# A change to a kernel

A Trainium2 kernel in Tile for eight cores. Each change is traced through the code before it is run; then its result is given, and at the end why.

## The inputs

From the reference program:

~~~python
kernel_name = 'mk_hybrid_d1_jaxref_r4_1ec242'
~~~

The reference program's inputs, by name, type and shape, before any split over the cores:

~~~text
L0_attn_a_x: bfloat16 [16, 512, 256]
L0_attn_a_w_qkv: bfloat16 [256, 768]
L0_attn_a_b_qkv: bfloat16 [768]
L0_attn_a_w_out: bfloat16 [256, 256]
L0_attn_a_b_out: bfloat16 [256]
L0_attn_b_Wq: bfloat16 [256, 512]
L0_attn_b_bq: bfloat16 [512]
L0_attn_b_Wk: bfloat16 [256, 512]
L0_attn_b_bk: bfloat16 [512]
L0_attn_b_Wv: bfloat16 [256, 512]
L0_attn_b_bv: bfloat16 [512]
L0_attn_b_Wg: bfloat16 [256, 512]
L0_attn_b_bg: bfloat16 [512]
L0_attn_b_Wo: bfloat16 [512, 256]
L0_attn_b_bo: bfloat16 [256]
L0_ffn_Wg: bfloat16 [16, 256]
L0_ffn_bias_corr: bfloat16 [16]
L0_ffn_W1: bfloat16 [16, 128, 256]
L0_ffn_W2: bfloat16 [16, 256, 128]
L0_ffn_Ws1: bfloat16 [256, 256]
L0_ffn_Ws2: bfloat16 [256, 256]
~~~

## The kernel

This version passes the check below.

~~~python
import concourse.bass as bass
import concourse.tile as tile
from concourse import mybir
from concourse.libnrt import PhysicalAddress, get_dma_mask_from_physical, logical_to_physical_core_id
BF = mybir.dt.bfloat16
F32 = mybir.dt.float32
ACTF = mybir.ActivationFunctionType
ALU = mybir.AluOpType
AX = mybir.AxisListType
NB = 2
S = 512
T = 4
D = 256
NH = 16
E = 16
EPS = 1e-5
CWE = 4
LAG = 4
SAFE_LO, SAFE_HI = 1e-20, 1e20
GB = (((0, 0, 256), (1, 128, 128)), ((0, 256, 256), (1, 256, 256), (2, 256, 256), (3, 384, 128)))
LB = (((0, 192, 0), (1, 192, 192)), ((2, 192, 128), (3, 128, 0)))
LO = (0, 256, 640, 512)
PTG = 3 * 7168
BAT = (PTG, 32768)
CWO = 36864
def columns(blocks):
    at, c = {}, 0
    for j, q, n in blocks:
        at[j] = c
        c += n
    return at, c
def input_shard_spec():
    return {"L0_attn_a_x": (("core_a", "core_b", "hbm"), None, None)}
class K:
    def nt(self, pool):
        n = "mm" if pool is self.mm else "acc" if pool is self.accp else "fh"
        return dict(name=n + "ps", tag=n)
def warm(tc, k, rhs, n):
    ps = k.fh.tile([128, 512], F32, name="fhps", tag="fh")
    w = rhs.free_size()
    for _ in range(n):
        tc.nc.tensor.matmul(ps[:, 0:w], lhsT=k.ident[:], rhs=rhs, start=True, stop=True, skip_group_check=True)
def setup(tc, k, ins):
    nc = tc.nc
    c = k.const
    k.pid = nc.sync.partition_id()
    k.xin = c.tile([128, NB, T, D], BF, name="xin")
    wqkv = c.tile([128, 2, 768], BF, name="wqkv")
    xv = ins["L0_attn_a_x"].rearrange("b (t p) d -> b p t d", p=128)
    nc.sync.dma_start(out=k.xin[:, 0], in_=xv[0])
    nc.scalar.dma_start(out=wqkv[:], in_=ins["L0_attn_a_w_qkv"].rearrange("(k p) n -> p k n", p=128))
    nc.sync.dma_start(out=k.xin[:, 1], in_=xv[1])
    k.ident = c.tile([128, 128], BF, name="ident")
    nc.gpsimd.memset(k.ident[:], 0.0)
    nc.gpsimd.affine_select(
        out=k.ident[:], in_=k.ident[:], compare_op=ALU.not_equal, fill=1.0,
        base=0, pattern=[[-1, 128]], channel_multiplier=1,
    )
    k.rl = c.tile([128, 2 * NB, 32], F32, name="rl")
    k.mhalf = c.tile([128, T], F32, name="mhalf")
    nc.gpsimd.memset(k.mhalf[:], -0.5)
    zero = c.tile([128, 512], BF, name="zero")
    nc.vector.memset(zero[:], 0.0)
    warm(tc, k, zero[:], 12)
    k.band = c.tile([128, 192], BF, name="band")
    nc.gpsimd.memset(k.band[:], 1.0)
    nc.gpsimd.affine_select(
        out=k.band[:], in_=k.band[:], compare_op=ALU.is_ge, fill=0.0, base=0,
        pattern=[[1, 192]], channel_multiplier=-1,
    )
    nc.gpsimd.affine_select(
        out=k.band[:], in_=k.band[:], compare_op=ALU.is_ge, fill=0.0, base=64,
        pattern=[[-1, 192]], channel_multiplier=1,
    )
    k.band2 = c.tile([128, 320], BF, name="band2")
    nc.vector.tensor_copy(out=k.band2[:, 0:128], in_=k.band[:, 0:128])
    nc.vector.tensor_copy(out=k.band2[:, 128:320], in_=k.band[:])
    bqkv = ins["L0_attn_a_b_qkv"]
    qkb = c.tile([128, 8], BF, name="qkb")
    nc.vector.memset(qkb[:], 0.0)
    src = bqkv[0:512].rearrange("(qk t g d) -> g d (qk t)", qk=2, t=4, g=4)
    with nc.allow_non_contiguous_dma("small bias"):
        for g in range(4):
            for r in range(2):
                nc.sync.dma_start(out=qkb[32 * g + 16 * r:32 * g + 16 * r + 16, :], in_=src[g])
    k.qkb = c.tile([128, 8], F32, name="qkbf")
    nc.vector.tensor_scalar(out=k.qkb[:, 0:4], in0=qkb[:, 0:4], scalar1=0.125, scalar2=None, op0=ALU.mult)
    nc.vector.tensor_copy(out=k.qkb[:, 4:8], in_=qkb[:, 4:8])
    k.wq = c.tile([128, 2, 512], BF, name="wqpad")
    k.wk = c.tile([128, 2, 512], BF, name="wkpad")
    for kk in range(2):
        for dst, o, sc in ((k.wk, 256, 1.0), (k.wq, 0, 0.125)):
            nc.scalar.activation(
                out=dst[:, kk].rearrange("p (h r d) -> p h r d", r=2, d=16),
                in_=wqkv[:, kk, o:o + 256].rearrange("p (h d) -> p h d", d=16).unsqueeze(2).to_broadcast([128, NH, 2, 16]),
                func=ACTF.Copy, scale=sc,
            )
    k.wv = wqkv
    k.va = [c.tile([128, T, NH, 17], BF, name=f"va{b}") for b in range(NB)]
    for b in range(NB):
        nc.vector.memset(k.va[b][:].rearrange("p t h d -> p (t h) d")[:, :, 16:17], 1.0)
    k.pt = [k.ov.tile([128, 4, 896], BF, name=f"ptl{n}", offset=n * 7168) for n in range(3)]
    for p in k.pt:
        for j in range(3):
            nc.vector.memset(p[:, :, LO[j] + 192:LO[j] + 256], 0.0)
def setup2(tc, k, ins):
    nc = tc.nc
    c = k.const
    bqkv = ins["L0_attn_a_b_qkv"]
    k.lt = c.tile([128, 4, 4], F32, name="ltm")
    nc.gpsimd.memset(k.lt[:], 1.0)
    nc.gpsimd.affine_select(
        out=k.lt[:], in_=k.lt[:], compare_op=ALU.is_gt, fill=0.0, base=0,
        pattern=[[1, 4], [-1, 4]], channel_multiplier=0,
    )
    k.wout = c.tile([128, 2, D], BF, name="wout")
    nc.sync.dma_start(out=k.wout[:], in_=ins["L0_attn_a_w_out"].rearrange("(k p) n -> p k n", p=128))
    boutb = c.tile([128, D], BF, name="boutb")
    nc.sync.dma_start(out=boutb[:], in_=ins["L0_attn_a_b_out"].partition_broadcast(128))
    bvc = c.tile([128, 2], BF, name="bvc")
    with nc.allow_non_contiguous_dma("small bias"):
        nc.sync.dma_start(out=bvc[:], in_=bqkv[512:768].rearrange("(k p) -> p k", p=128))
    bvb = c.tile([128, 2, 128], BF, name="bvb")
    nc.vector.tensor_copy(out=bvb[:], in_=bvc[:].unsqueeze(2).to_broadcast([128, 2, 128]))
    ps = k.fh.tile([128, 512], F32, name="fhps", tag="fh")
    for kk in range(2):
        nc.tensor.matmul(ps[:, 0:D], lhsT=bvb[:, kk, :], rhs=k.wout[:, kk, :], start=kk == 0, stop=kk == 1)
    k.b1 = c.tile([128, D], F32, name="b1")
    nc.vector.tensor_tensor(out=k.b1[:], in0=ps[:, 0:D], in1=boutb[:], op=ALU.add)
    k.res = [k.resp.tile([128, T, D], F32, name=f"resA{b}", tag="x", bufs=5) for b in range(NB)]
    for b in range(NB):
        nc.gpsimd.tensor_tensor(
            out=k.res[b][:], in0=k.xin[:, b],
            in1=k.b1[:].unsqueeze(1).to_broadcast([128, T, D]), op=ALU.add,
        )
    yield
def setup_ffn(tc, k, ins):
    nc = tc.nc
    c = k.const
    k.w1 = c.tile([128, 2, 18 * 128], BF, name="w1T")
    k.w2 = c.tile([128, 18, D], BF, name="w2T")
    k.wg = c.tile([128, 2, E], BF, name="wgT")
    tr = nc.sync.dma_start_transpose
    tr(out=k.wg[:], in_=ins["L0_ffn_Wg"])
    tr(out=k.w1[:, :, 2048:2304], in_=ins["L0_ffn_Ws1"])
    tr(out=k.w1[:, :, 0:2048], in_=ins["L0_ffn_W1"].rearrange("e i h -> (e i) h"))
    tr(out=k.w2[:, 16:18, :], in_=ins["L0_ffn_Ws2"])
    tr(out=k.w2[:, 0:16, :].rearrange("p e h -> p (e h)").unsqueeze(1), in_=ins["L0_ffn_W2"].rearrange("e h i -> (e h) i"))
    ecb = c.tile([128, E], BF, name="ecb")
    nc.sync.dma_start(out=ecb[:], in_=ins["L0_ffn_bias_corr"].partition_broadcast(128))
    k.ecb = c.tile([128, E], F32, name="ecbf")
    nc.vector.tensor_copy(out=k.ecb[:], in_=ecb[:])
def setup_b(tc, k, ins):
    nc = tc.nc
    c = k.const
    wT = {}
    for nm in ("Wq", "Wk"):
        wT[nm] = k.stage.tile([128, 4, 256], BF, name="T" + nm)
        nc.sync.dma_start_transpose(out=wT[nm][:], in_=ins["L0_attn_b_" + nm])
    wn = {}
    for nm in ("Wv", "Wg"):
        wn[nm] = c.tile([128, 2, 512], BF, name="b" + nm)
        nc.sync.dma_start(out=wn[nm][:], in_=ins["L0_attn_b_" + nm].rearrange("(k p) n -> p k n", p=128))
    k.bwv, k.bwg = wn["Wv"], wn["Wg"]
    k.bwo = c.tile([128, 4, D], BF, name="bWo")
    nc.sync.dma_start(out=k.bwo[:], in_=ins["L0_attn_b_Wo"].rearrange("(k p) n -> p k n", p=128))
    cols = k.stage.tile([128, 3, 4], BF, name="bcols")
    with nc.allow_non_contiguous_dma("small bias"):
        for n, nm in enumerate(("bq", "bk", "bg")):
            nc.sync.dma_start(out=cols[:, n, :], in_=ins["L0_attn_b_" + nm].rearrange("(d p) -> p d", p=128))
    k.bg = c.tile([128, 4], F32, name="bbg")
    nc.vector.tensor_scalar(out=k.bg[:], in0=cols[:, 2, :], scalar1=0.5, scalar2=None, op0=ALU.mult)
    k.bv = c.tile([128, 512], BF, name="bbv")
    nc.gpsimd.memset(k.bv[:], 0.0)
    nc.sync.dma_start(out=k.bv[0:1, :], in_=ins["L0_attn_b_bv"].rearrange("(o n) -> o n", o=1))
    bo = c.tile([128, D], BF, name="bbo")
    nc.sync.dma_start(out=bo[:], in_=ins["L0_attn_b_bo"].partition_broadcast(128))
    k.bo = bo
    yield
    k.M = c.tile([128, 2, D], BF, name="bM")
    for m in range(2):
        ps = k.accp.tile([128, 512], F32, name="accps", tag="acc")
        for d in range(4):
            nc.tensor.matmul(
                ps[:, 0:D], lhsT=wT["Wq"][:, d, m * 128:(m + 1) * 128], rhs=wT["Wk"][:, d, :],
                start=d == 0, stop=d == 3,
            )
        nc.vector.tensor_copy(out=k.M[:, m, :], in_=ps[:, 0:D])
        yield
    k.u = c.tile([128, 2], F32, name="bu")
    k.w = c.tile([128, 2, 128], BF, name="bw")
    k.c0 = c.tile([128, 1], F32, name="bc0")
    bqb = k.stage.tile([128, 4, 128], BF, name="bqb")
    nc.vector.tensor_copy(out=bqb[:], in_=cols[:, 0, :].unsqueeze(2).to_broadcast([128, 4, 128]))
    for dst, nm, bcol in ((k.u, "Wk", 0), (k.w, "Wq", 1)):
        for m in range(2):
            ps = k.accp.tile([128, 512], F32, name="accps", tag="acc")
            for d in range(4):
                nc.tensor.matmul(ps[:, 0:1], lhsT=wT[nm][:, d, m * 128:(m + 1) * 128], rhs=cols[:, bcol, d:d + 1], start=d == 0, stop=d == 3)
            if nm == "Wk":
                nc.vector.tensor_copy(out=dst[:, m:m + 1], in_=ps[:, 0:1])
            else:
                nc.vector.tensor_copy(out=dst[:, m, :], in_=ps[:, 0:1].to_broadcast([128, 128]))
    ps = k.accp.tile([128, 512], F32, name="accps", tag="acc")
    for d in range(4):
        nc.tensor.matmul(ps[:, 0:1], lhsT=bqb[:, d, :], rhs=cols[:, 1, d:d + 1], start=d == 0, stop=d == 3)
    nc.vector.tensor_copy(out=k.c0[:], in_=ps[:, 0:1])
    k.ones = c.tile([128, 128], BF, name="ones")
    nc.gpsimd.memset(k.ones[:], 1.0)
    k.row0 = c.tile([128, 128], BF, name="row0")
    nc.gpsimd.memset(k.row0[:], 0.0)
    nc.gpsimd.memset(k.row0[0:1, :], 1.0)
    k.cmask = c.tile([128, 128], BF, name="cmask")
    nc.gpsimd.memset(k.cmask[:], 0.0)
    nc.gpsimd.affine_select(
        out=k.cmask[:], in_=k.cmask[:], compare_op=ALU.is_ge, fill=-1e30, base=0,
        pattern=[[-1, 128]], channel_multiplier=1,
    )
def layernorm(tc, k, src, h, hT, dve=False, pool=None):
    nc = tc.nc
    pool = pool or k.mm
    nt = src.shape[1]
    st = k.small.tile([128, nt, 6], F32, name="lnst")
    mv = k.small.tile([128, nt, 2], F32, name="lnmv")
    for t in range(nt):
        nc.vector.bn_stats(out=st[:, t, :], in_=src[:, t, :])
        nc.vector.bn_aggr(out=mv[:, t, :], in_=st[:, t, :])
    ve = k.small.tile([128, nt], F32, name="lnve")
    nc.gpsimd.tensor_scalar(out=ve[:], in0=mv[:, :, 1], scalar1=EPS, scalar2=None, op0=ALU.add)
    rs = k.small.tile([128, nt], F32, name="lnrs")
    nc.gpsimd.tensor_tensor(out=rs[:], in0=ve[:], in1=k.mhalf[:, 0:nt], op=ALU.pow)
    ps = pool.tile([128, 2, nt * 128], BF, **k.nt(pool))
    for t in range(nt):
        nc.vector.tensor_scalar(
            out=h[:, t, :], in0=src[:, t, :], scalar1=mv[:, t, 0:1], scalar2=rs[:, t:t + 1],
            op0=ALU.subtract, op1=ALU.mult,
        )
        for kk in range(2):
            nc.tensor.transpose(ps[:, kk, t * 128:(t + 1) * 128], h[:, t, kk * 128:(kk + 1) * 128], k.ident[:])
    (nc.vector.tensor_copy if dve else nc.scalar.copy)(out=hT, in_=ps[:])
def attn_a_qkv(tc, k, b):
    nc = tc.nc
    early = k.accp if b else k.mm
    h = k.act.tile([128, T, D], BF, name="h")
    hT = k.act.tile([128, 2, 512], BF, name="hT")
    layernorm(tc, k, k.xin[:, b], h, hT[:], dve=b > 0, pool=early)
    yield
    qT = k.act.tile([128, 4, 512], BF, name="qT", tag="a4b")
    kT = k.act.tile([128, 4, 512], BF, name="kT", tag="a4a")
    va = k.va[b]
    for hg in range(4):
        for dst, w, n in ((kT, k.wk, 4), (qT, k.wq, 0)):
            ps = early.tile([128, 512], F32, **k.nt(early))
            for kk in range(2):
                nc.tensor.matmul(
                    ps[:], lhsT=w[:, kk, hg * 128:(hg + 1) * 128], rhs=hT[:, kk, :], start=kk == 0, stop=kk == 1
                )
            bias = k.qkb[:, n + hg:n + hg + 1]
            if n:
                nc.vector.tensor_scalar(out=dst[:, hg, :], in0=ps[:], scalar1=bias, scalar2=None, op0=ALU.add)
            else:
                nc.scalar.activation(out=dst[:, hg, :], in_=ps[:], func=ACTF.Identity, bias=bias)
        yield
        if hg == 0:
            for t2 in range(2):
                ps = early.tile([128, 2, D], F32, **k.nt(early))
                for t in range(2):
                    for kk in range(2):
                        tt = t2 * 2 + t
                        nc.tensor.matmul(
                            ps[:, t, :], lhsT=hT[:, kk, tt * 128:(tt + 1) * 128], rhs=k.wv[:, kk, 512:768],
                            start=kk == 0, stop=kk == 1,
                        )
                nc.vector.tensor_copy(
                    out=va[:, 2 * t2:2 * t2 + 2, :, 0:16], in_=ps[:].rearrange("p t (h d) -> p t h d", d=16)
                )
            yield
    return qT, kT
def attn_a_out(tc, k, hf, cx, res, x1):
    nc = tc.nc
    cps = k.mm.tile([128, 2, 256], BF, name="mmps", tag="mm")
    for i in range(2):
        for kk in range(2):
            nc.tensor.transpose(cps[:, kk, i * 128:(i + 1) * 128], cx[:, i, kk * 128:(kk + 1) * 128], k.ident[:])
    cT = k.act.tile([128, 2, 256], BF, name="cT")
    nc.scalar.copy(out=cT[:], in_=cps[:])
    ps = k.mm.tile([128, 2, D], F32, name="mmps", tag="mm")
    for t in range(2):
        for kk in range(2):
            nc.tensor.matmul(
                ps[:, t, :], lhsT=cT[:, kk, t * 128:(t + 1) * 128], rhs=k.wout[:, kk, :],
                start=kk == 0, stop=kk == 1,
            )
    sl = slice(2 * hf, 2 * hf + 2)
    nc.vector.tensor_tensor(out=x1[:, sl, :], in0=ps[:], in1=res[:, sl, :], op=ALU.add)
def attn_a(tc, k, b, hf, qk, x1):
    nc = tc.nc
    qT, kT = qk.out
    va = k.va[b]
    cx = k.act.tile([128, 2, D], BF, name="cx")
    pt = {}
    def scores(hg):
        if hg:
            banks = (LB[hf],)
            dst = k.pt[hg - 1]
        else:
            at, w = columns(GB[hf])
            banks = [[(j, n, at[j]) for j, q, n in GB[hf]]]
            if w > 512:
                banks = [banks[0][0:2], banks[0][2:]]
            dst = k.ov.tile([128, 4, w], BF, name="ptg", tag="ptg", bufs=2, offset=PTG)
        pt[hg] = dst
        for bank in banks:
            c0 = min(o for _, _, o in bank)
            w = sum(n for _, n, _ in bank)
            for hp in range(2):
                ps2 = [k.mm.tile([128, 512], F32, name="mmps", tag="mm") for _ in range(2)]
                for j, n, o in bank:
                    q = max(j * 128, hf * 256) if hg == 0 else j * 128
                    for hh in range(2):
                        g = hp * 2 + hh
                        r = slice(32 * g, 32 * g + 32)
                        nc.tensor.matmul(
                            ps2[hh][:, o - c0:o - c0 + n], lhsT=kT[r, hg, j * 128:(j + 1) * 128],
                            rhs=qT[r, hg, q:q + n], start=True, stop=True,
                            tile_position=(32 * g, 0),
                        )
                for hh in range(2):
                    g, ps = hp * 2 + hh, ps2[hh]
                    if hg == 0:
                        nc.scalar.activation(out=dst[:, g, c0:c0 + w], in_=ps[:, 0:w], func=ACTF.Exp)
                    elif hf == 0:
                        nc.scalar.activation(
                            out=dst[:, g, 0:512].rearrange("p (j n) -> p j n", j=2)[:, :, 0:192],
                            in_=ps[:, 0:384].rearrange("p (j n) -> p j n", j=2), func=ACTF.Exp,
                        )
                    else:
                        nc.scalar.activation(out=dst[:, g, 512:832], in_=ps[:, 0:320], func=ACTF.Exp)
                yield
        if hg == 0:
            for j in (2 * hf, 2 * hf + 1):
                v = dst[:, :, at[j]:at[j] + 128]
                nc.gpsimd.affine_select(
                    out=v, in_=v, compare_op=ALU.is_ge, fill=0.0, base=0,
                    pattern=[[0, 4], [1, 128]], channel_multiplier=-1,
                )
        elif hf == 0:
            for g2 in range(2):
                v = dst[:, 2 * g2:2 * g2 + 2, 0:512].rearrange("p h (j n) -> p h j n", j=2)[:, :, :, 0:192]
                nc.vector.tensor_tensor(
                    out=v, in0=v, in1=k.band[:].unsqueeze(1).unsqueeze(1).to_broadcast([128, 2, 2, 192]), op=ALU.mult
                )
        else:
            eng = nc.gpsimd if hg == 2 else nc.vector
            v = dst[:, :, 512:832]
            eng.tensor_tensor(
                out=v, in0=v, in1=k.band2[:].unsqueeze(1).to_broadcast([128, 4, 320]), op=ALU.mult
            )
    def values(hgs):
        ps = k.mm.tile([128, 512], F32, name="mmps", tag="mm")
        for n, hg in enumerate(hgs):
            for i2 in range(2):
                i = 2 * hf + i2
                for g in range(4):
                    if hg:
                        cols = [(i, LO[i])] + ([(i - 1, LO[i - 1] + 128)] if i else [])
                    else:
                        at, _ = columns(GB[hf])
                        cols = [(j, at[j] + i * 128 - max(j * 128, hf * 256)) for j in range(i + 1)]
                    c0 = ((n * 4 + g) * 2 + i2) * 17
                    for m, (j, o) in enumerate(cols):
                        nc.tensor.matmul(
                            ps[:, c0:c0 + 17], lhsT=pt[hg][:, g, o:o + 128], rhs=va[:, j, 4 * hg + g, :],
                            start=m == 0, stop=m == len(cols) - 1,
                        )
        nh = 4 * len(hgs)
        pv = ps[:, 0:nh * 34].rearrange("p (h i d) -> p h i d", i=2, d=17)
        rl = k.rl[:, 2 * b + hf, 8 * hgs[0]:8 * hgs[0] + 2 * nh].rearrange("p (h i d) -> p h i d", i=2, d=1)
        nc.vector.reciprocal(out=rl, in_=pv[:, :, :, 16:17])
        h0 = 4 * hgs[0]
        nc.vector.tensor_tensor(
            out=cx[:, :, h0 * 16:(h0 + nh) * 16].rearrange("p i (h d) -> p h i d", d=16),
            in0=pv[:, :, :, 0:16], in1=rl.to_broadcast([128, nh, 2, 16]), op=ALU.mult,
        )
    yield from scores(0)
    yield from scores(1)
    yield from scores(2)
    values((0, 1))
    yield
    yield from scores(3)
    values((2, 3))
    yield
    attn_a_out(tc, k, hf, cx, k.res[b], x1)
def unsafe_rows(tc, k):
    nc = tc.nc
    rl = k.rl[:].rearrange("p u c -> p (u c)")
    ge = k.small.tile([128, 64 * NB], F32, name="flge", tag="rrp")
    cnt = k.small.tile([128, 1], F32, name="flcnt")
    nc.vector.tensor_scalar(out=ge[:], in0=rl, scalar1=SAFE_LO, scalar2=None, op0=ALU.is_ge)
    nc.vector.scalar_tensor_tensor(
        out=ge[:], in0=rl, scalar=SAFE_HI, in1=ge[:], op0=ALU.is_le, op1=ALU.mult, accum_out=cnt[:])
    cb = k.small.tile([128, 1], BF, name="flcb")
    nc.vector.tensor_copy(out=cb[:], in_=cnt[:])
    ps = k.mm.tile([128, 512], F32, name="mmps", tag="mm")
    nc.tensor.matmul(ps[:, 0:1], lhsT=k.ones[:], rhs=cb[:], start=True, stop=True)
    k.flag = k.const.tile([128, 2], BF, name="flag")
    nc.vector.tensor_scalar(
        out=k.flag[:], in0=ps[:, 0:1].to_broadcast([128, 2]), scalar1=128 * 64 * NB - 0.5, scalar2=None, op0=ALU.is_lt)
def attn_a_safe(tc, k, b, hf, qk, res, x1):
    nc = tc.nc
    qT, kT = qk
    va = k.va[b]
    cx = k.act.tile([128, 2, D], BF, name="cx")
    for i2 in range(2):
        i = 2 * hf + i2
        n = (i + 1) * 128
        for hd in range(NH):
            hg, g = divmod(hd, 4)
            r = slice(32 * g, 32 * g + 32)
            ps = k.mm.tile([128, 512], F32, name="mmps", tag="mm")
            nc.tensor.matmul(
                ps[:, 0:n], lhsT=qT[r, hg, i * 128:(i + 1) * 128], rhs=kT[r, hg, 0:n],
                start=True, stop=True, tile_position=(32 * g, 0),
            )
            sc = k.ov.tile([128, 512], F32, name="safes", tag="safes", bufs=2, offset=0)
            nc.vector.tensor_copy(out=sc[:, 0:n], in_=ps[:, 0:n])
            nc.gpsimd.affine_select(
                out=sc[:, 0:n], in_=sc[:, 0:n], compare_op=ALU.is_ge, fill=-3e38, base=i * 128,
                pattern=[[-1, n]], channel_multiplier=1,
            )
            if hg:
                nc.gpsimd.affine_select(
                    out=sc[:, 0:n], in_=sc[:, 0:n], compare_op=ALU.is_ge, fill=-3e38, base=64 - i * 128,
                    pattern=[[1, n]], channel_multiplier=-1,
                )
            nm = k.small.tile([128, 1], F32, name="safem")
            nc.vector.tensor_reduce(out=nm[:], in_=sc[:, 0:n], axis=AX.X, op=ALU.max)
            nc.vector.tensor_scalar(out=nm[:], in0=nm[:], scalar1=-1.0, scalar2=None, op0=ALU.mult)
            pe = k.ov.tile([128, 512], BF, name="safep", tag="safep", bufs=2, offset=4096)
            l = k.small.tile([128, 1], F32, name="safel")
            nc.scalar.activation(out=pe[:, 0:n], in_=sc[:, 0:n], func=ACTF.Exp, bias=nm[:], accum_out=l[:])
            nc.vector.reciprocal(out=l[:], in_=l[:])
            pt = k.mm.tile([128, 512], BF, name="mmps", tag="mm")
            for j in range(i + 1):
                nc.tensor.transpose(pt[:, j * 128:(j + 1) * 128], pe[:, j * 128:(j + 1) * 128], k.ident[:])
            pT = k.ov.tile([128, 512], BF, name="safet", tag="safet", bufs=2, offset=6144)
            nc.vector.tensor_copy(out=pT[:, 0:n], in_=pt[:, 0:n])
            av = k.mm.tile([128, 512], F32, name="mmps", tag="mm")
            for j in range(i + 1):
                nc.tensor.matmul(
                    av[:, 0:16], lhsT=pT[:, j * 128:(j + 1) * 128], rhs=va[:, j, hd, 0:16], start=j == 0, stop=j == i)
            nc.vector.tensor_scalar(
                out=cx[:, i2, hd * 16:(hd + 1) * 16], in0=av[:, 0:16], scalar1=l[:], scalar2=None, op0=ALU.mult)
    attn_a_out(tc, k, hf, cx, res, x1)
def safe_program(tc, k):
    nc = tc.nc
    for b in range(NB):
        qk = Job(attn_a_qkv(tc, k, b), 1).finish()
        res = k.resp.tile([128, T, D], F32, name="resS", tag="x", bufs=5)
        nc.gpsimd.tensor_tensor(
            out=res[:], in0=k.xin[:, b], in1=k.b1[:].unsqueeze(1).to_broadcast([128, T, D]), op=ALU.add)
        x1 = k.resp.tile([128, T, D], F32, name="x1S", tag="x", bufs=5)
        for hf in range(2):
            attn_a_safe(tc, k, b, hf, qk, res, x1)
        x2 = k.resp.tile([128, T, D], F32, name="x2S", tag="x", bufs=5)
        pre = ffn_pre(tc, k, x1, (0, 4))
        for hf in range(2):
            Job(ffn(tc, k, x1, hf, pre[hf], y=x2), 1).finish()
        st = StateB(k, b, x2)
        for hf in range(2):
            Job(attn_b(tc, k, st, hf), 1).finish()
        pre = ffn_pre(tc, k, st.x3, (0, 4))
        for hf in range(2):
            def sink(y):
                every = k.ov.tile([128, 8, 2 * D], BF, name="everyS", tag="everyS", bufs=1, offset=8192)
                with tc.collective(replica_groups=[list(range(8))], shared_outs=[every[:]], sems=1) as cc:
                    inc = cc.remote_dma_broadcast_einops(
                        every[:], y[:].rearrange("p t d -> p (t d)"), remote_sem=cc.sems[0], repeat="R p f -> S p R f")
                    cc.wait_inc(cc.sems[0], inc, acquire=[every[:]])
                o = k.out.rearrange("(r b) (h t p) d -> b h t p r d", b=2, h=2, p=128)[b, hf]
                for t in range(2):
                    nc.sync.dma_start(out=o[t], in_=every[:, :, t * D:(t + 1) * D])
            Job(ffn(tc, k, st.x3, hf, pre[hf], sink=sink), 1).finish()
def router(tc, k, hT, T, pool, pe=False):
    nc = tc.nc
    v = nc.vector
    sm = k.small
    ps = pool.tile([128, 512], F32, **k.nt(pool))
    for t in range(T):
        for kk in range(2):
            nc.tensor.matmul(
                ps[:, t * E:(t + 1) * E], lhsT=hT[:, kk, t * 128:(t + 1) * 128], rhs=k.wg[:, kk, :],
                start=kk == 0, stop=kk == 1,
            )
    s = sm.tile([128, T, E], F32, name="rs")
    nc.scalar.activation(out=s[:].rearrange("p t e -> p (t e)"), in_=ps[:, 0:T * E], func=ACTF.Exp, scale=-1.0)
    v.tensor_scalar(out=s[:], in0=s[:], scalar1=1.0, scalar2=None, op0=ALU.add)
    v.reciprocal(out=s[:], in_=s[:])
    c = sm.tile([128, T, E], F32, name="rc")
    v.tensor_tensor(out=c[:], in0=s[:], in1=k.ecb[:].unsqueeze(1).to_broadcast([128, T, E]), op=ALU.add)
    c4 = c[:].rearrange("p t (g x) -> p (t g) x", x=4)
    pr = sm.tile([128, T * 4, 6], F32, name="rpr")
    v.tensor_tensor(out=pr[:, :, 0:3], in0=c4[:, :, 0:3], in1=c4[:, :, 1:4], op=ALU.add)
    v.tensor_tensor(out=pr[:, :, 3:5], in0=c4[:, :, 0:2], in1=c4[:, :, 2:4], op=ALU.add)
    v.tensor_tensor(out=pr[:, :, 5:6], in0=c4[:, :, 0:1], in1=c4[:, :, 3:4], op=ALU.add)
    gs = sm.tile([128, T, 4], F32, name="rgs")
    v.tensor_reduce(out=gs[:].rearrange("p t g -> p (t g)"), in_=pr[:], axis=AX.X, op=ALU.max)
    ga = gs[:].unsqueeze(3).to_broadcast([128, T, 4, 4])
    gb = gs[:].unsqueeze(2).to_broadcast([128, T, 4, 4])
    ls = sm.tile([128, T, 4, 8], F32, name="rls")
    v.tensor_tensor(out=ls[:, :, :, 4:8], in0=gb, in1=ga, op=ALU.is_equal)
    v.tensor_tensor(out=ls[:, :, :, 0:4], in0=gb, in1=ga, op=ALU.is_gt)
    v.tensor_tensor(out=ls[:, :, :, 4:8], in0=ls[:, :, :, 4:8], in1=k.lt[:].unsqueeze(1).to_broadcast([128, T, 4, 4]), op=ALU.mult)
    gm = sm.tile([128, T * 4], F32, name="rgm")
    v.tensor_reduce(out=gm[:], in_=ls[:].rearrange("p t a b -> p (t a) b"), axis=AX.X, op=ALU.add)
    arr = sm.tile([128, T, 20], F32, name="rarr")
    v.memset(arr[:, :, 16:20], -3e38)
    v.scalar_tensor_tensor(
        out=arr[:, :, 0:16].rearrange("p t (g x) -> p t g x", x=4),
        in0=gm[:].rearrange("p (t g) -> p t g", g=4).unsqueeze(3).to_broadcast([128, T, 4, 4]), scalar=1.5,
        in1=c[:].rearrange("p t (g x) -> p t g x", x=4), op0=ALU.is_lt, op1=ALU.mult,
    )
    m8 = sm.tile([128, T, 8], F32, name="rm8")
    for t in range(T):
        v.max(out=m8[:, t, :], in_=arr[:, t, 0:16])
    v.memset(m8[:, :, 4:8], -3e38)
    rp = sm.tile([128, T, 20], F32, name="rrp")
    for t in range(T):
        v.match_replace(out=rp[:, t, :], in_to_replace=m8[:, t, :], in_values=arr[:, t, :], imm_value=1e30)
    w = sm.tile([128, T, E], F32, name="rw")
    sw = sm.tile([128, T], F32, name="rsw")
    for t in range(T):
        v.scalar_tensor_tensor(
            out=w[:, t, :], in0=rp[:, t, 0:16], scalar=1e29, in1=s[:, t, :], op0=ALU.is_ge, op1=ALU.mult,
            accum_out=sw[:, t:t + 1],
        )
    v.tensor_scalar(out=sw[:], in0=sw[:], scalar1=1e-20, scalar2=0.4, op0=ALU.add, op1=ALU.mult)
    v.reciprocal(out=sw[:], in_=sw[:])
    cw = (k.const if pe else sm).tile([128, T, E], BF, name="rcwp" if pe else "rcw")
    v.tensor_tensor(out=cw[:], in0=w[:], in1=sw[:].unsqueeze(2).to_broadcast([128, T, E]), op=ALU.mult)
    if pe:
        return cw
    for t in range(T):
        nc.tensor.matmul(ps[0:E, t * 128:(t + 1) * 128], lhsT=cw[:, t, :], rhs=k.ident[:], start=True, stop=True)
    cwT = sm.tile([16, T * 128], BF, name="rcwT")
    v.tensor_copy(out=cwT[:], in_=ps[0:E, 0:T * 128])
    dr = k.dram.tile([16, T * 128], BF, name="cwd")
    nc.sync.dma_start(out=dr[:], in_=cwT[:])
    ne = CWE * 4 // T
    out = []
    for q in range(E // ne):
        cwb = k.ov.tile([128, ne, T * 128], BF, name="cwb", tag="cwb", bufs=6, offset=CWO)
        k.lastcw = nc.sync.dma_start(
            out=cwb[:].rearrange("p e t -> p (e t)"),
            in_=dr[ne * q:ne * (q + 1), :].rearrange("e t -> (e t)").partition_broadcast(128),
        )
        out.append(cwb)
    return out
def ffn_pre(tc, k, x, tiles, pool=None, pe=False):
    nc = tc.nc
    t0, nt = tiles
    with tc.high_priority():
        h = k.act.tile([128, nt, D], BF, name="hf")
        hT = k.act.tile([128, 2, nt * 128], BF, name="hTf", bufs=3)
        layernorm(tc, k, x[:, t0:t0 + nt, :], h, hT[:], pool=pool)
        cwb = router(tc, k, hT, nt, pool or k.mm, pe)
    ne = CWE * 4 // nt
    def half(n):
        q0 = n * 256
        def weights(ep):
            if pe:
                ps = k.mm.tile([128, 2, 256], F32, name="mmps", tag="mm")
                for e in range(2):
                    for t in range(2):
                        nc.tensor.matmul(
                            ps[:, e, t * 128:(t + 1) * 128],
                            lhsT=cwb[:, 2 * n + t, 2 * ep + e:2 * ep + e + 1].to_broadcast([128, 128]),
                            rhs=k.ident[:], start=True, stop=True,
                        )
                return ps[:]
            q, e0 = divmod(2 * ep, ne)
            return cwb[q][:, e0:e0 + 2, q0:q0 + 256]
        return hT[:, :, q0:q0 + 256], weights
    return [half(n) for n in range(nt // 2)]
def ffn(tc, k, x, hf, pre, y=None, sink=None, last=False):
    nc = tc.nc
    hT, weights = pre
    order = [8] + list(range(8))
    acc = k.accp.tile([128, 2, D], F32, name="accps", tag="acc")
    hid = {}
    def up(n):
        ep = order[n]
        r = hid[n] = k.hid.tile([128, 2, 256], BF, name="hr")
        ps = k.fh.tile([128, 2, 256], F32, name="fhps", tag="fh")
        for e in range(2):
            for kk in range(2):
                nc.tensor.matmul(
                    ps[:, e], lhsT=k.w1[:, kk, (ep * 2 + e) * 128:(ep * 2 + e + 1) * 128], rhs=hT[:, kk], start=kk == 0, stop=kk == 1
                )
        nc.scalar.activation(out=r[:], in_=ps[:], func=ACTF.Relu)
        if n % 4 == 3:
            nc.scalar.activation(out=r[:], in_=r[:], func=ACTF.Square)
        else:
            eng = nc.gpsimd if n % 3 == 2 else nc.vector
            eng.tensor_tensor(out=r[:], in0=r[:], in1=r[:], op=ALU.mult)
    def down(n, ts=(0, 1)):
        ep, r = order[n], hid[n]
        if ep != 8 and 0 in ts:
            nc.vector.tensor_tensor(out=r[:], in0=r[:], in1=weights(ep), op=ALU.mult)
        for t in ts:
            for e in range(2):
                nc.tensor.matmul(
                    acc[:, t, :], lhsT=r[:, e, t * 128:(t + 1) * 128],
                    rhs=k.w2[:, ep * 2 + e, :],
                    start=(n == 0 and e == 0 and t == 0), stop=(n == 8 and e == 1),
                    skip_group_check=True,
                )
    if last:
        for n in range(9 + LAG):
            if n < 9:
                up(n)
            if n >= LAG:
                down(n - LAG, (0,))
            yield
        for t in range(2):
            if t:
                for n in range(9):
                    down(n, (1,))
            yh = k.resp.tile([128, D], BF, name="yt", tag="xo", bufs=4)
            nc.vector.tensor_tensor(out=yh[:], in0=acc[:, t, :], in1=x[:, 2 * hf + t, :], op=ALU.add)
            sink(t, yh)
        return
    for n in range(9 + LAG):
        if n < 9:
            up(n)
        if n >= LAG:
            down(n - LAG)
        yield
    sl = slice(2 * hf, 2 * hf + 2)
    if sink is None:
        nc.vector.tensor_tensor(out=y[:, sl, :], in0=acc[:], in1=x[:, sl, :], op=ALU.add)
    else:
        yh = k.resp.tile([128, 2, D], BF, name="yh", tag="xo", bufs=4)
        nc.vector.tensor_tensor(out=yh[:], in0=acc[:], in1=x[:, sl, :], op=ALU.add)
        sink(yh)
class StateB:
    def __init__(self, k, b, x):
        self.x = x
        self.h = k.act.tile([128, T, D], BF, name="bh", tag="h")
        self.hT = k.act.tile([128, 2, 512], BF, name="bhT", tag="hT")
        self.qp = k.act.tile([128, 2, 512], BF, name="qp", tag="a4a")
        self.rT = k.act.tile([128, 512], BF, name="brT")
        self.at = k.ov.tile([128, 4, 512], BF, name=f"bat{b}", offset=BAT[b])
        self.xb = k.resp.tile([128, T, D], F32, name="xb", tag="x", bufs=5)
        self.x3 = k.resp.tile([128, T, D], F32, name="x3", tag="x", bufs=5)
def attn_b(tc, k, s, hf):
    nc = tc.nc
    t0, c0 = 2 * hf, 256 * hf
    cs = slice(c0, c0 + 256)
    ts_ = slice(t0, t0 + 2)
    layernorm(tc, k, s.x[:, ts_, :], s.h[:, ts_, :], s.hT[:, :, cs])
    hT, qp, at = s.hT, s.qp, s.at
    yield
    nc.gpsimd.tensor_tensor(
        out=s.xb[:, ts_, :], in0=s.x[:, ts_, :], in1=k.bo[:].unsqueeze(1).to_broadcast([128, 2, D]), op=ALU.add)
    ps = k.mm.tile([128, 2, 256], F32, name="mmps", tag="mm")
    for m in range(2):
        for kk in range(2):
            nc.tensor.matmul(ps[:, m], lhsT=k.M[:, kk, m * 128:(m + 1) * 128], rhs=hT[:, kk, cs], start=kk == 0, stop=kk == 1)
    for m in range(2):
        nc.scalar.activation(out=qp[:, m, cs], in_=ps[:, m], func=ACTF.Identity, bias=k.u[:, m:m + 1])
    ps = k.mm.tile([128, 512], F32, name="mmps", tag="mm")
    for kk in range(2):
        nc.tensor.matmul(ps[:, 0:256], lhsT=k.w[:, kk, :], rhs=hT[:, kk, cs], start=kk == 0, stop=kk == 1)
    nc.vector.tensor_scalar(out=s.rT[:, cs], in0=ps[:, 0:256], scalar1=k.c0[:], scalar2=None, op0=ALU.add)
    yield
    ps = k.mm.tile([128, 2, 128], F32, name="mmps", tag="mm")
    nc.tensor.matmul(ps[:], lhsT=k.ident[:], rhs=k.cmask[:].unsqueeze(1).to_broadcast([128, 2, 128]),
                     start=True, stop=False, skip_group_check=True)
    for i in range(2):
        sl = slice(c0 + i * 128, c0 + (i + 1) * 128)
        for kk in range(2):
            nc.tensor.matmul(ps[:, i, :], lhsT=qp[:, kk, sl], rhs=hT[:, kk, sl], start=False, stop=kk == 1, skip_group_check=True)
    nm = k.small.tile([128, 2], F32, name="bnm")
    nc.vector.tensor_reduce(out=nm[:], in_=ps[:], axis=AX.X, op=ALU.max)
    sc = 512 ** -0.5
    nc.vector.tensor_scalar(out=nm[:], in0=nm[:], scalar1=-sc, scalar2=None, op0=ALU.mult)
    pe = k.act.tile([128, 2, 128], BF, name="bpe")
    sm = k.small.tile([128, 2], F32, name="bsm")
    for i in range(2):
        nc.scalar.activation(out=pe[:, i, :], in_=ps[:, i, :], func=ACTF.Exp, bias=nm[:, i:i + 1], scale=sc, accum_out=sm[:, i:i + 1])
    nc.vector.reciprocal(out=sm[:], in_=sm[:])
    nc.vector.tensor_tensor(out=pe[:], in0=pe[:], in1=sm[:].unsqueeze(2).to_broadcast([128, 2, 128]), op=ALU.mult)
    for bank in (((0, 128, 128),),) if hf == 0 else (((0, 256, 256), (1, 256, 256)), ((2, 384, 128),)):
        ps = k.mm.tile([128, 512], F32, name="mmps", tag="mm")
        o = 0
        for j, q, n in bank:
            for kk in range(2):
                nc.tensor.matmul(ps[:, o:o + n], lhsT=hT[:, kk, j * 128:(j + 1) * 128], rhs=qp[:, kk, q:q + n],
                                 start=kk == 0, stop=False)
            nc.tensor.matmul(ps[:, o:o + n], lhsT=k.row0[:], rhs=s.rT[:, q:q + n], start=False, stop=True)
            o += n
        j, q, n = bank[0]
        nc.vector.tensor_copy(
            out=at[:, j:j + len(bank), q:q + n], in_=ps[:, 0:o].rearrange("p (j n) -> p j n", j=len(bank)))
    yield
    pt = k.mm.tile([128, 2, 128], BF, name="mmps", tag="mm")
    for i in range(2):
        nc.tensor.transpose(pt[:, i, :], pe[:, i, :], k.ident[:])
    for i in range(2):
        nc.vector.tensor_copy(out=at[:, t0 + i, c0 + i * 128:c0 + (i + 1) * 128], in_=pt[:, i, :])
    yield
    parts = [(j, max(c0, j * 128) - c0) for j in range(t0 + 2)]
    ps = k.mm.tile([128, 2, 256], F32, name="mmps", tag="mm")
    for m in range(2):
        for j, o in parts:
            nc.tensor.matmul(ps[:, m, o:256], lhsT=s.h[:, j, m * 128:(m + 1) * 128], rhs=at[:, j, c0 + o:c0 + 256],
                             start=j == 0 and m == 0, stop=j == t0 + 1, skip_group_check=True)
    g = k.act.tile([128, 2, 256], BF, name="bgT")
    nc.scalar.mul(out=g[:], in_=ps[:], mul=0.5)
    ps = k.mm.tile([128, 512], F32, name="mmps", tag="mm")
    for j, o in parts:
        nc.tensor.matmul(ps[:, o:256], lhsT=k.ones[:], rhs=at[:, j, c0 + o:c0 + 256],
                         start=j == 0, stop=j == t0 + 1, skip_group_check=True)
    rsum = k.act.tile([128, 256], BF, name="brs")
    nc.scalar.mul(out=rsum[:], in_=ps[:, 0:256], mul=0.5)
    yield
    th = k.act.tile([128, 4, 256], BF, name="bth", tag="a4b")
    oT = k.act.tile([128, 4, 256], BF, name="boT", tag="a4b")
    for d2 in range(2):
        ps = k.mm.tile([128, 2, 256], F32, name="mmps", tag="mm")
        for d in range(2):
            ds = slice((2 * d2 + d) * 128, (2 * d2 + d + 1) * 128)
            for kk in range(2):
                nc.tensor.matmul(ps[:, d], lhsT=k.bwg[:, kk, ds], rhs=hT[:, kk, cs], start=kk == 0, stop=kk == 1)
        for d in range(2):
            dd = 2 * d2 + d
            nc.scalar.activation(out=th[:, dd, :], in_=ps[:, d], func=ACTF.Tanh, bias=k.bg[:, dd:dd + 1], scale=0.5)
        ps = k.mm.tile([128, 2, 256], F32, name="mmps", tag="mm")
        for d in range(2):
            ds = slice((2 * d2 + d) * 128, (2 * d2 + d + 1) * 128)
            for kk in range(2):
                nc.tensor.matmul(ps[:, d], lhsT=k.bwv[:, kk, ds], rhs=g[:, kk, :], start=kk == 0, stop=False)
            nc.tensor.matmul(ps[:, d], lhsT=k.bv[:, ds], rhs=rsum[:], start=False, stop=True)
        nc.vector.scalar_tensor_tensor(
            out=oT[:, 2 * d2:2 * d2 + 2, :], in0=th[:, 2 * d2:2 * d2 + 2, :], scalar=1.0, in1=ps[:], op0=ALU.add, op1=ALU.mult)
        yield
    ps = k.mm.tile([128, 2, D], F32, name="mmps", tag="mm")
    for t in range(2):
        for d in range(4):
            nc.tensor.matmul(ps[:, t, :], lhsT=oT[:, d, t * 128:(t + 1) * 128], rhs=k.bwo[:, d, :], start=d == 0, stop=d == 3)
    nc.vector.tensor_tensor(out=s.x3[:, ts_, :], in0=ps[:], in1=s.xb[:, ts_, :], op=ALU.add)
def send(tc, k, cc, n, y):
    for arm in tc.SwitchCoreId([mybir.EngineType.Pool], n=128):
        rank = arm.logical % 8
        phys = logical_to_physical_core_id(arm.logical - rank, arm.node_id_4)
        to = PhysicalAddress.from_phys(phys, node_id=arm.node_id_4)
        cc.remote_dma(
            k.every[n][:, rank, :], y, remote_sem=cc.sems[n], pid=to.pnc, routing_id=to.rid,
            dma_engine_mask=get_dma_mask_from_physical(arm.pa.phys, phys),
        )
        if rank == 0:
            inc = sum(
                get_dma_mask_from_physical(logical_to_physical_core_id(arm.logical + r, arm.node_id_4), phys).bit_count()
                for r in range(8)
            )
            cc.wait_inc(cc.sems[n], inc, acquire=[k.every[n][:]])
def store(tc, k, n):
    nc = tc.nc
    unit = min(n, 3)
    tiles = (0, 1) if n < 3 else (n - 3,)
    o = k.out.rearrange("(r b) (h t p) d -> b h t p r d", b=2, h=2, p=128)[unit // 2, unit % 2]
    with tc.If(k.pid == 0):
        for i, t in enumerate(tiles):
            for rh in range(2):
                nc.sync.dma_start(
                    out=o[t, :, 4 * rh:4 * rh + 4, :],
                    in_=k.every[n][:, 4 * rh:4 * rh + 4, i * D:(i + 1) * D],
                )
class Job:
    def __init__(self, gen, steps):
        self.gen, self.steps, self.n, self.done, self.out = gen, steps, 0, False, None
    def step(self, n=1):
        for _ in range(n):
            if self.done:
                return
            try:
                next(self.gen)
                self.n += 1
            except StopIteration as e:
                self.done, self.out = True, e.value
    def finish(self):
        while not self.done:
            self.step()
        return self.out
def weave(*jobs, until=lambda: False):
    while not until() and not all(j.done for j in jobs):
        min((j for j in jobs if not j.done), key=lambda j: j.n / j.steps).step()
def kernel(tc, ins, outs):
    nc = tc.nc
    ins = {n: t[tuple(slice(None) for _ in t.shape)] for n, t in ins.items()}
    out = outs[0][tuple(slice(None) for _ in outs[0].shape)]
    k = K()
    from contextlib import ExitStack
    with ExitStack() as es:
        P = lambda **a: es.enter_context(tc.tile_pool(**a))
        k.const = P(name="const", bufs=1)
        k.ov = P(name="ov", bufs=1)
        k.stage = P(name="stage", bufs=1)
        k.act = P(name="act", bufs=2)
        k.small = P(name="small", bufs=2)
        k.resp = P(name="resp", bufs=2)
        k.hid = P(name="hid", bufs=11)
        k.dram = P(name="dramp", bufs=2, space=bass.MemoryType.DRAM)
        k.mm = P(name="mm", bufs=4, space=bass.MemoryType.PSUM)
        k.fh = P(name="fh", bufs=2, space=bass.MemoryType.PSUM)
        k.accp = P(name="accp", bufs=2, space=bass.MemoryType.PSUM)
        def run(gen):
            return Job(gen, 1).finish()
        setup(tc, k, ins)
        a0 = Job(attn_a_qkv(tc, k, 0), 6)
        a0.step(2)
        run(setup2(tc, k, ins))
        a0.finish()
        x1 = [k.resp.tile([128, T, D], F32, name=f"x1{b}", tag="x", bufs=5) for b in range(NB)]
        x2 = [None, None]
        setup_ffn(tc, k, ins)
        a1 = Job(attn_a_qkv(tc, k, 1), 6)
        sb = Job(setup_b(tc, k, ins), 4)
        sb.step()
        at = [[Job(attn_a(tc, k, b, hf, q, x1[b]), 10) for hf in range(2)] for b, q in enumerate((a0, a1))]
        weave(at[0][0], a1, until=lambda: at[0][0].n == 9)
        at[0][1].step(4)
        at[0][0].finish()
        pre = ffn_pre(tc, k, x1[0], (0, 2), k.fh)
        weave(at[0][1], a1, until=lambda: at[0][1].n == 8)
        a1.finish()
        weave(at[0][1], sb, until=lambda: at[0][1].n == 11)
        sb.finish()
        at[1][0].step(2)
        at[0][1].finish()
        pre += ffn_pre(tc, k, x1[0], (2, 2), k.fh)
        x2[0] = k.resp.tile([128, T, D], F32, name="x20", tag="x", bufs=5)
        f0 = [Job(ffn(tc, k, x1[0], hf, pre[hf], y=x2[0]), 14) for hf in range(2)]
        at[1][0].step(2)
        weave(at[1][0], f0[0], until=lambda: at[1][0].n >= 9)
        at[1][1].step(4)
        weave(at[1][0], f0[0])
        pre = ffn_pre(tc, k, x1[1], (0, 2), k.fh)
        weave(at[1][1], f0[1], until=lambda: at[1][1].done)
        s0 = StateB(k, 0, x2[0])
        b0 = Job(attn_b(tc, k, s0, 0), 8)
        weave(b0, f0[1])
        pre += ffn_pre(tc, k, x1[1], (2, 2))
        run(attn_b(tc, k, s0, 1))
        x2[1] = k.resp.tile([128, T, D], F32, name="x21", tag="x", bufs=5)
        for hf in range(2):
            run(ffn(tc, k, x1[1], hf, pre[hf], y=x2[1]))
        pre0 = ffn_pre(tc, k, s0.x3, (0, 4))
        k.out = out
        k.every = [
            k.ov.tile([128, 8, w * D], BF, name=f"every{n}", offset=o)
            for n, (w, o) in enumerate(((2, 0), (2, 8192), (2, 16384), (1, 24576), (1, 28672)))
        ]
        flat = lambda y: y[:].rearrange("p t d -> p (t d)")
        s1 = StateB(k, 1, x2[1])
        unsafe_rows(tc, k)
        flags = k.const.tile([128, 8, 2], BF, name="flags")
        with tc.collective(replica_groups=[list(range(8))], shared_outs=[e[:] for e in k.every] + [flags[:]], sems=6) as cc:
            inc = cc.remote_dma_broadcast_einops(flags[:], k.flag[:], remote_sem=cc.sems[5], repeat="R p f -> S p R f")
            cc.wait_inc(cc.sems[5], inc, acquire=[flags[:]])
            with tc.high_priority():
                run(attn_b(tc, k, s1, 0))
            pre1 = ffn_pre(tc, k, s1.x3, (0, 2))
            with tc.high_priority():
                run(attn_b(tc, k, s1, 1))
            pre1 += ffn_pre(tc, k, s1.x3, (2, 2), pe=True)
            run(ffn(tc, k, s0.x3, 0, pre0[0], sink=lambda y: send(tc, k, cc, 0, flat(y))))
            run(ffn(tc, k, s0.x3, 1, pre0[1], sink=lambda y: send(tc, k, cc, 1, flat(y))))
            run(ffn(tc, k, s1.x3, 0, pre1[0], sink=lambda y: send(tc, k, cc, 2, flat(y))))
            with tc.issue_after(k.lastcw.ins):
                for n in range(3):
                    store(tc, k, n)
            run(ffn(tc, k, s1.x3, 1, pre1[1], last=True, sink=lambda t, y: send(tc, k, cc, 3 + t, y[:])))
        store(tc, k, 3)
        store(tc, k, 4)
        fs = k.small.tile([1, 1], mybir.dt.int32, name="flsum")
        nc.vector.tensor_reduce(out=fs[:], in_=flags[0:1, :, 0], axis=AX.X, op=ALU.max)
        bad = nc.values_load(fs[0:1, 0:1], min_val=0, max_val=1)
        with tc.If(bad > 0):
            safe_program(tc, k)
~~~

## The check

Each version is built for the chip and then run in the instruction-level simulator with its race detector on. The run must end, and the outputs must be finite and agree with the reference within bounds. A version can fail by a data race, a semaphore race, a deadlock, NaN or inf, wrong values, a read of memory that it has not written, or a refusal by the build. The simulator fills memory that was never written with NaN and refuses most reads of bytes that still belong to an earlier tile. Tile gives a tile its slot at its first write; tiles of one tag take their slots in the order in which the code first writes them, while other ready work may be reordered; a deadlock over slots is found when the kernel is built. The race detector takes semaphore waits and drains, with what follows from them, as order. Queue order serves between TensorE's matmuls and transposes, except in the row-tile case below; on another engine it does not order a compute instruction's write after an earlier compute instruction's read, whatever the distance. It also counts as data races, when nothing orders them, two engines on one PSUM bank and 32-partition quadrant, reads included; two matmuls from different row tiles of one tiling mode into one bank and quadrant; and two Pool instructions in which different Q7 cores both read or both write the same 16 partitions, the cores being counted from each operand's start partition. A wait on an engine's compute instruction covers its earlier compute instructions. Most reads of SBUF or PSUM bytes last written under another tensor's name are refused, padding included.

## Change 1, to the kernel above

~~~diff
--- before.py
+++ after.py
@@ -842,15 +842,11 @@
         pre += ffn_pre(tc, k, x1[0], (2, 2), k.fh)
         x2[0] = k.resp.tile([128, T, D], F32, name="x20", tag="x", bufs=5)
         f0 = [Job(ffn(tc, k, x1[0], hf, pre[hf], y=x2[0]), 14) for hf in range(2)]
-        at[1][0].step(2)
-        weave(at[1][0], f0[0], until=lambda: at[1][0].n >= 9)
-        at[1][1].step(4)
         weave(at[1][0], f0[0])
         pre = ffn_pre(tc, k, x1[1], (0, 2), k.fh)
-        weave(at[1][1], f0[1], until=lambda: at[1][1].done)
         s0 = StateB(k, 0, x2[0])
         b0 = Job(attn_b(tc, k, s0, 0), 8)
-        weave(b0, f0[1])
+        weave(at[1][1], f0[1], b0)
         pre += ffn_pre(tc, k, x1[1], (2, 2))
         run(attn_b(tc, k, s0, 1))
         x2[1] = k.resp.tile([128, T, D], F32, name="x21", tag="x", bufs=5)
~~~

### Trace

1. Hunk, line by line.
 - `at[1][0].step(2)`, the weave up to `n >= 9` and `at[1][1].step(4)` are removed. `weave(at[1][0], f0[0])` now runs both whole: `mm`, `fh` and `acc` PSUM tags, `ptg` and `x1[1]`.
 - The separate weave of `at[1][1]` with `f0[1]` up to `at[1][1].done` is removed.
 - `weave(b0, f0[1])` becomes `weave(at[1][1], f0[1], b0)`. Batch 0's second attention and batch 1's last half of the first attention are now interleaved. Shared tags: `mm` (4 slots); `a4a`, `a4b`, `h`, `hT` (`act`, 2 slots); `x` (`resp`, 5 slots); `ov` offsets.

2. Does `b0` read data not yet traced as written? `attn_b(..., 0)` reads `s.x[:, 0:2]`, that is `x2[0]` tiles 0 and 1, which `f0[0]` writes through `nc.vector.tensor_tensor(out=y[:, sl, :], ...)`. `weave(at[1][0], f0[0])` has no `until`, so `f0[0]` ends before the new weave. `f0[1]` writes tiles 2 and 3 only. `x1[1]` tiles 0:2, for `ffn_pre(tc, k, x1[1], (0, 2), k.fh)`, are written at the end of `at[1][0]`, also finished. The data order holds.

3. Yields per job. `at[1][1]` has hf=1. `columns(GB[1])` gives 256+256+256+128 = 896 > 512, so `scores(0)` has two banks and 4 yields; `scores(1)` 2, `scores(2)` 2, `values((0, 1))` 1, `scores(3)` 2, `values((2, 3))` 1. That is 12 yields, paced as 10. Steps 10 and 11 hold the score matmuls of `scores(3)`. `f0[1]` has 13 yields, paced as 14. `b0` has 7 yields, paced as 8: layernorm, qp/rT, scores, transposes, g/rsum, d2=0, d2=1, then a last step with the output matmuls.

4. `weave` steps the least `j.n / j.steps`, ties going to list order (at, f, b). First trips: at 1, f 1, b 1 (0.125), f 2, at 2 (0.2), b 2 (0.25), f 3, at 3, f 4, b 3 (0.375).
 Middle: f 5, at 4, f 6, b 4 (0.5), at 5, f 7, at 6 (0.6), f 8, b 5 (0.625), f 9, at 7 (0.7), b 6 (0.75).
 Last: f 10, at 8 (0.8), f 11, b 7 (0.875), f 12, at 9 (0.9), f 13, then b at 0.875 runs its last step before at at 0.9 takes step 10. Thus `b0` is wholly traced before `scores(3)` of `at[1][1]`.

5. Which slots do `b0`'s `act` tiles need? `a4a`: kT of a0, kT of a1, then `qp`; `qp` takes a0's slot, whose readers `at[0][*]` are done. `h` and `hT` likewise reuse a0's slots. These close, because `at[0][1].finish()` is earlier.

6. `a4b`: `qT` of a0, `qT` of a1, then `th = k.act.tile(..., tag="a4b")` and `oT = k.act.tile(..., tag="a4b")`. `k.act = P(name="act", bufs=2)`. `th` takes a0's slot. `oT` then needs another slot: `th` cannot give its own up, as `in0=th[:, 2 * d2:2 * d2 + 2, :]` is read by the very instruction that writes `oT`. The only other slot is a1's `qT`, which is released after all its readers, the last being `rhs=qT[r, hg, q:q + n]` with hg = 3 in `at[1][1]` steps 10 and 11.

7. Can the scheduler move those score matmuls ahead of the `oT` write? They write new `mm` tiles (`ps2`), and tiles of one tag get their first write in code order. Before them in code stands `b0`'s final `ps = k.mm.tile([128, 2, D], ...)`, first written by `nc.tensor.matmul(ps[:, t, :], lhsT=oT[:, d, ...], ...)`. That needs `oT` written.
 The circle: `oT` first write → release of a1's `qT` → `scores(3)` matmuls → their `mm` first writes → `b0`'s final `mm` first write → `oT`. No free `mm` slot breaks it, since it rests on first-write order and not on slot count. In the old order `at[1][1].done` preceded `b0`, so the last `qT` reader came first.

8. Remaining places. `bat0` lies at 21504..25600, over the first `ptg` slot (21504..28672). Which slot `at[1][1]`'s `ptg` gets is not settled by the printed lines; at worst this adds another wait. `accps` and `hr` belong to `f0[1]` alone here and close.

9. Weighing: the circle in step 7 stands on every schedule that keeps first-write order within a tag, and it is met while the kernel is built, before any simulated value or race. The forecast is a slot deadlock over `a4b` and `mm`.

Verdict before the run: it deadlocks (chance of passing: 4 in 100).

### Result

The version deadlocked.

~~~text
concourse.bass_interp.DeadlockException: Deadlock detected!
Tile rarr_2383 (needed by I-2384, InstMemset from kernel.py::517) is waiting for a slot of tag 'rarr' (without tag= or offset=, a tile's tag is its name) of pool 'small' (bufs=2); all of that tag's slots are held by rarr_1718, rarr_2163.
Tile every0_2203 (needed by I-2227, InstRemoteDMABroadcastHostgenTriggerAnt from kernel.py::865) is waiting for a slot of tag 'offset=0 bytes=8192 bufs=1 align_bytes=32' of pool 'ov' (bufs=1); live tiles on the bytes of that tag's free slots: ptl1_187.
Tile every1_2204 (needed by I-2227, InstRemoteDMABroadcastHostgenTriggerAnt from kernel.py::865) is waiting for a slot of tag 'offset=8192 bytes=8192 bufs=1 align_bytes=32' of pool 'ov' (bufs=1); live tiles on the bytes of that tag's free slots: ptl1_187, ptl2_188.
Tile every2_2205 (needed by I-2227, InstRemoteDMABroadcastHostgenTriggerAnt from kernel.py::865) is waiting for a slot of tag 'offset=16384 bytes=8192 bufs=1 align_bytes=32' of pool 'ov' (bufs=1); live tiles on the bytes of that tag's free slots: bat0_1263, ptl2_188.
Tile every3_2206 (needed by I-2227, InstRemoteDMABroadcastHostgenTriggerAnt from kernel.py::865) is waiting for a slot of tag 'offset=24576 bytes=4096 bufs=1 align_bytes=32' of pool 'ov' (bufs=1); live tiles on the bytes of that tag's free slots: bat0_1263.
Tile boT_1492 (needed by I-1507, InstTensorScalarPtr from kernel.py::745) is waiting for a slot of tag 'a4b' of pool 'act' (bufs=2); all of that tag's slots are held by bth_1491, qT_377.
If the tiles on a line above must be live at the same time, raise bufs= for their tag or give some of them another tag.
If tiles on the same bytes must be live at the same time, give one of them other bytes, for example with offset= or a larger ring window.
Core 0, ins I-1600, InstMatmult from kernel.py::751 deadlocked waiting for instruction I-1507, InstTensorScalarPtr from kernel.py::745 to complete in instruction I-1600
[cut]
~~~

## Trying a fix

Steps 6 and 7 found it: `boT_1492` waits for an `a4b` slot while `bth_1491` and `qT_377` hold both, and I-1600, the `lhsT=oT` matmul, waits for I-1507. The `oT` write must follow `scores(3)`; pacing `b0` in 4 keeps the three-way weave.

~~~diff
--- before.py
+++ after.py
@@ -846,5 +846,5 @@
         pre = ffn_pre(tc, k, x1[1], (0, 2), k.fh)
         s0 = StateB(k, 0, x2[0])
-        b0 = Job(attn_b(tc, k, s0, 0), 8)
+        b0 = Job(attn_b(tc, k, s0, 0), 4)
         weave(at[1][1], f0[1], b0)
         pre += ffn_pre(tc, k, x1[1], (2, 2))
~~~

At five steps `b0` stands at 1.25, while `at[1][1]` at twelve stands at 1.2, so `at[1][1]` finishes before `th` and `oT` are traced. Step five, at 1.0, follows both `scores(3)` steps and `values((0, 1))`, which also closes a possible wait of `bat0` on `ptg`. No space is added. `x3` can take a slot of tag `x` after `at[1][1]`. The remaining risk is a hidden race in the new interleaving, which looks small. Chance of passing: 88 in 100.

The patched version passed the check.

The pass confirms that pacing `b0` in 4 removes the deadlock with the three-way weave kept (not run on a chip). It does not show whether `bat0` had to wait for `ptg`. This is a cure: batch 1's `qT` gets its last reader before `oT`. It gives up the interleaving of `b0`'s steps 6 to 8 with `at[1][1]`, and of its steps 5 to 8 with `f0[1]`, which is done before `b0`'s fifth step. "must follow `scores(3)`" is too strong, since a tag of its own for `boT` is another place to mend, untried here.

## Why change 1 failed

The deciding rule is Tile's, as the check states it: tiles of one tag are first written in code order, so a score matmul's new `mm` tile cannot pass the one at the end of `b0`. That link is inferred from the rule, not named in the message. Before the change, the weave with `until=lambda: at[1][1].done` put every `qT` reader ahead of `b0`.

On a chip. The build stops while the instructions are being ordered, so no program exists and nothing reaches a chip.

The trace in hindsight. Steps 6 and 7 decided it. The counts in steps 3 and 4 (12, 13 and 7 yields, and the pick order) recompute correctly.

Step 1, "now runs both whole", is false: `at[1][0]` enters that weave at n = 2, from the kept `at[1][0].step(2)` before `at[0][1].finish()`.

Step 5, "because `at[0][1].finish()` is earlier", is wrong for `h` and `hT`: their readers lie in `attn_a_qkv`, so `a0.finish()` closes them. It is right for `kT`.

Step 8 left the `ptg` slot open. The message lists `bat0_1263` as live, so it did get its bytes. Its "at worst this adds another wait" is too mild: had `at[1][1]`'s `ptg` held them, `bat0` would have waited for `values((0, 1))` in step 9, whose `mm` tile is traced after those of `b0` that read `bat0`, and that is a second circle. In the patched version step 9 of `at[1][1]` is traced before `b0`'s fifth step, the first whose `mm` tiles read `bat0`, so that circle is closed for either slot.

To carry over. When interleaved jobs are re-woven, run the step counts to find the trace order. Then take each tile that must reuse a slot. Neither a reader of the old tile, nor anything that reader needs, may make the first write of a tile traced after another tile of the same tag whose first write needs the new tile. A reader that is only traced late, with no such tag and nothing else (a dependency, held slots, a control-flow block, a fixed order) in its way, can still be moved ahead.
